# A change to a kernel

A Trainium2 kernel in raw Bass. Each change is traced through the code before it is run; then its result is given, and at the end why.

## The inputs

From the reference program:

~~~python
kernel_name = 'mk_dlrm_tower_d1_rec_r8_a25f33'
~~~

The reference program's inputs, by name, type and shape:

~~~text
dense_ctx: float32 [512, 16]
ids: int32 [512, 32]
tbl_0: float32 [125000, 64]
tbl_1: float32 [125000, 64]
tbl_2: float32 [125000, 64]
tbl_3: float32 [1250, 64]
tbl_4: float32 [1000, 64]
tbl_5: float32 [12500, 64]
tbl_6: float32 [12500, 64]
tbl_7: float32 [12500, 64]
tbl_8: float32 [1250, 64]
tbl_9: float32 [1250, 64]
tbl_10: float32 [1000, 64]
tbl_11: float32 [1250, 64]
tbl_12: float32 [1250, 64]
tbl_13: float32 [1000, 64]
tbl_14: float32 [1250, 64]
tbl_15: float32 [1250, 64]
tbl_16: float32 [1000, 64]
tbl_17: float32 [1250, 64]
tbl_18: float32 [1250, 64]
tbl_19: float32 [1000, 64]
tbl_20: float32 [1250, 64]
tbl_21: float32 [1250, 64]
tbl_22: float32 [1250, 64]
tbl_23: float32 [1250, 64]
tbl_24: float32 [1250, 64]
tbl_25: float32 [12500, 64]
tbl_26: float32 [1250, 64]
tbl_27: float32 [12500, 64]
tbl_28: float32 [12500, 64]
tbl_29: float32 [1250, 64]
tbl_30: float32 [12500, 64]
tbl_31: float32 [1250, 64]
W_top1: float32 [272, 512]
b_top1: float32 [512]
W_top2: float32 [512, 256]
b_top2: float32 [256]
W_top3: float32 [256, 1]
L0_rec_W0: float32 [128, 1024]
L0_rec_b0: float32 [128]
L0_rec_W1: float32 [128, 4096]
L0_rec_b1: float32 [128]
~~~

## The kernel

This version passes the check below.

~~~python
import concourse.bass as bass
from concourse import mybir
from contextlib import ExitStack
import numpy as np
B = 512
M = 32
D = 64
O = 128
HALF = M // 2
SHIFTS = 4
LAST = 4
QUART = HALF // 2
GRAM = QUART
OUTER, INNER, SQUARE, NEXT = 0, 16, 24, 32
NEAR = QUART * (QUART + 1) // 2
FAR = HALF
PAIRS = NEAR + 2 * FAR
COLS = PAIRS + GRAM + 1
VCOLS = NEAR + 1 + FAR
WIDE_Z = HALF + QUART
XS = QUART * WIDE_Z + QUART * HALF
UNIT = 32
SUB = UNIT // 2
GROUP = 8
UNITS = 4
CHUNK = UNIT * UNITS
CHUNKS = B // CHUNK
ALL = CHUNKS * UNITS
PER_GATHER = 128 // M
TILES = UNIT // PER_GATHER
NARROW = 2
BLOCKS = [(u, 2) for u in range(0, ALL - 2, 2)] + [(ALL - 2, 1), (ALL - 1, 1)]
TOP1, TOP2 = 512, 256
DENSE = 16
BANK = 512
W1_PARTS = (0, 2, 8, 16, 24, 32)
def build(nc, table, ids, base, w1t, w0p, w0x, w0g, cin_b, top1, top1d, top2, top3, b_top, dense, out):
    F32, I32 = mybir.dt.float32, mybir.dt.int32
    ALU, ACT = mybir.AluOpType, mybir.ActivationFunctionType
    with ExitStack() as ctx:
        def sb(name, cols, dt=F32):
            return ctx.enter_context(nc.sbuf_tensor(name, [128, cols], dt))
        def sem(name):
            return ctx.enter_context(nc.semaphore(name))
        def at(t, col, dims, part=0, parts=128):
            row = t[:, :].ap[0][0]
            return bass.AP(t[:, :].tensor, part * row + col, [[row, parts]] + dims)
        t_sb = sb("t_sb", 2 * COLS * CHUNK)
        coef = sb("coef", M * XS)
        coef_t_at = COLS * CHUNK
        rows = sb("rows", UNITS * TILES * D)
        prod = [sb(f"prod{n}", SUB // 2 * 4 * COLS) for n in range(4)]
        xx = [sb(f"xx{n}", SUB * M) for n in range(2)]
        w1_sb = sb("w1_sb", M * O)
        w0g_sb = sb("w0g_sb", GRAM * O)
        ident = sb("ident", 128)
        stack = [sb(f"stack{n}", UNIT * n) for n in (1, 2)]
        acc_sb = [sb(f"acc_sb{n}", 2 * O) for n in range(2)]
        hid1 = [sb(f"hid1_{n}", TOP1) for n in range(2)]
        hid2 = [sb(f"hid2_{n}", TOP2) for n in range(2)]
        y_sb = sb("y_sb", B)
        cin_bias = sb("cin_bias", 4)
        top_bias = sb("top_bias", 6)
        top3_sb = sb("top3_sb", 2)
        idx = sb("idx", ALL * TILES, I32)
        cross = coef
        near_in, far_in = 0, 2 * 4 * (NEAR + 1)
        cross_in = far_in + 2 * 2 * 4 * FAR
        base_in = cross_in + 2 * 4 * QUART * WIDE_Z
        ids_in = base_in + idx.shape[1]
        w0p_at = coef_t_at + 128 * VCOLS
        w0x_at = w0p_at + 2 * 4 * VCOLS
        top1_at, top1d_at = 0, 2 * TOP1
        top2_at = top1d_at + TOP1
        dense_at = top2_at + 4 * TOP2
        z_at = dense_at + B
        psum = ctx.enter_context(nc.psum_tensor("psum", [128, 8 * BANK], F32))
        def bank(n, col=0, cols=BANK, part=0, parts=128):
            return psum[part:part + parts, n * BANK + col:n * BANK + col + cols]
        XT = (0, 6)
        ACC = 1
        TG = 2
        TOP = 7
        ACC_BANK = [ACC] * (len(BLOCKS) - 2) + [TOP, XT[0]]
        Z_BANK = [TOP] * (len(BLOCKS) - 3) + [ACC, XT[1], XT[1]]
        C_BANKS = (TOP, ACC, TG, TG + 1)
        W_BANKS = (TG, TG + 1, TG + 2, TG + 3, ACC, TOP)
        ids_in_sb = sem("ids_in_sb")
        w0p_in_sb, w0x_in_sb = sem("w0p_in_sb"), sem("w0x_in_sb")
        w1_in_sb = [sem(f"w1_in_sb{n}") for n in range(len(W1_PARTS) - 1)]
        small_in_sb = sem("small_in_sb")
        top_in_sb = sem("top_in_sb")
        w0g_in_sb = sem("w0g_in_sb")
        idx_ready = sem("idx_ready")
        ident_zero, ident_ready = sem("ident_zero"), sem("ident_ready")
        gathered = [[sem(f"gathered{s}_{g}") for g in range(2)] for s in range(UNITS)]
        xt_done = sem("xt_done")
        xx_ready = sem("xx_ready")
        gram_ready = sem("gram_ready")
        prod_ready = sem("prod_ready")
        fills_ready = sem("fills_ready")
        w0_ready = sem("w0_ready")
        bias_ready = sem("bias_ready")
        t_done = sem("t_done")
        t_copied = [sem(f"t_copied{p}") for p in range(2)]
        packed = [sem(f"packed{b}") for b in range(len(BLOCKS))]
        block_done = sem("block_done")
        acc_copied = sem("acc_copied")
        z_done, z_copied = sem("z_done"), sem("z_copied")
        stack_ready = sem("stack_ready")
        u_done = sem("u_done")
        u_copied = [sem(f"u_copied{n}") for n in range(2)]
        fold_step = sem("fold_step")
        coef_tr = sem("coef_tr")
        coef_ready = [sem(f"coef_ready{n}") for n in range(2)]
        l1_done, l1_ready = sem("l1_done"), sem("l1_ready")
        l2_done, l2_ready = sem("l2_done"), sem("l2_ready")
        l3_done, l3_ready = sem("l3_done"), sem("l3_ready")
        stored = sem("stored")
        PAIR_BY = [int(x in (1, 4, 7, 10, 17, 20, 23)) for x in range(M)]
        CROSS_BY = [0] * M
        W_BY = PAIR_BY + CROSS_BY
        V_GROUPS = -(-VCOLS // 4)
        COPIER = [0] * 8 + [n % 2 for n in range(8, V_GROUPS)]
        FOLD_NEAR, FOLD_ALL = 10, 12
        TOP_DMAS = 6
        def wait(eng, s, n):
            if n > 0:
                eng.wait_ge(s, n)
        block = ctx.enter_context(nc.Block())
        def t_at(u):
            return u // UNITS % 2 * COLS * CHUNK + u % UNITS * UNIT
        def copier(group, p):
            return int(p == 1 and group % 2 == 1)
        def copied(n, groups):
            return sum(copier(i, p) == n if i // 4 >= NARROW else p == n == 0 for i in range(groups) for p in range(2))
        def transpose_rows(pe, u, g):
            pe.wait_ge(gathered[u % UNITS][g], 16 * TILES // 2 * (u // UNITS + 1))
            for ready in (xx_ready, prod_ready):
                wait(pe, ready, 2 * (u - 1) + g + 1)
            for t in range(TILES // 4):
                c = (u % UNITS * TILES + TILES // 2 * g + 2 * t) * D
                last = pe.matmul(bank(XT[g], 128 * t, 128), rows[:, c:c + 2 * D], ident[:, :],
                                 is_transpose=True, start=True, stop=True)
            last.then_inc(xt_done, 1)
        def narrow_group(pe, u, v):
            g = v // 2
            p, x0 = prod[2 * (u % 2) + g], g * SUB // 2 * M
            for n in range(GROUP // 2):
                j = GROUP // 2 * (v % 2) + n
                x = x0 + j * M
                for k in range(2):
                    for e in range(2):
                        y = (4 * j + 2 * k + e) * COLS
                        for r in range(2):
                            last = pe.matmul(bank(TG + 2 * (v % 2) + r, n * COLS, COLS, 32 * (2 * e + k), M),
                                             xx[u % 2][D * r:D * (r + 1), x:x + M],
                                             p[D * r:D * (r + 1), y:y + COLS], start=True, stop=True)
            return last
        def wide_group(pe, u, v):
            g = v // 2
            p, x0 = prod[2 * (u % 2) + g], g * SUB // 2 * M
            for n in range(2):
                for i in range(2):
                    j = 4 * (v % 2) + 2 * i + n
                    x, y = x0 + j * M, 4 * j * COLS
                    for k in range(2):
                        for r in range(2):
                            last = pe.matmul(bank(TG + 2 * (v % 2) + r, 2 * n * COLS, 2 * COLS, 32 * (2 * i + k), M),
                                             xx[u % 2][D * r:D * (r + 1), x:x + M],
                                             p[D * r:D * (r + 1), y + 2 * k * COLS:y + 2 * (k + 1) * COLS],
                                             start=True, stop=True)
            return last
        def t_group(pe, u, v):
            if v % 2 == 0:
                pe.wait_ge(gram_ready, 2 * u + v // 2 + 1)
                pe.wait_ge(prod_ready, 2 * u + v // 2 + 1)
            for n in range(2):
                wait(pe, t_copied[n], copied(n, 4 * u + v - 1))
            last = (narrow_group if u < NARROW else wide_group)(pe, u, v)
            last.then_inc(t_done, 1)
        def copy_t(eng, copy, n, u, v):
            if u == UNITS and v < 2:
                eng.wait_ge(coef_tr, V_GROUPS)
            if u >= 2 * UNITS:
                eng.wait_ge(block_done, (u - 2 * UNITS) // 2 + 1)
            eng.wait_ge(t_done, 4 * u + v + 1)
            if u < NARROW:
                src = at(psum, (TG + 2 * (v % 2)) * BANK, [[1, COLS], [BANK, 2], [COLS, GROUP // 2]])
                dst = at(t_sb, t_at(u) + v * GROUP // 2, [[CHUNK, COLS], [SUB, 2], [1, GROUP // 2]])
                copy(dst, src).then_inc(t_copied[n], 1)
            for p in range(2 if u >= NARROW else 0):
                if copier(4 * u + v, p) != n:
                    continue
                for e in range(2):
                    src = at(psum, (TG + 2 * (v % 2)) * BANK + e * COLS, [[1, COLS], [BANK, 2], [2 * COLS, 2]], D * p, D)
                    dst = at(t_sb, t_at(u) + v * GROUP + 4 * p, [[CHUNK, COLS], [2, 2], [1, 2]], D * e, D)
                    last = copy(dst, src)
                last.then_inc(t_copied[n], 1)
        def act_copy_t(act, u, v):
            copy_t(act, lambda o, i: act.activation(o, i, ACT.Copy), 0, u, v)
        def dve_copy_t(dve, u, v):
            copy_t(dve, dve.tensor_copy, 1, u, v)
        def act_xx(act, u, g):
            act.wait_ge(xt_done, 2 * u + g + 1)
            wait(act, t_done, 4 * (u - 2) + 2 * (g + 1))
            x0 = g * SUB // 2 * M
            act.activation(xx[u % 2][:, x0:x0 + SUB // 2 * M], bank(XT[g], 0, SUB // 2 * M), ACT.Copy).then_inc(xx_ready, 1)
        def act_gram(act, u, g):
            act.wait_ge(xx_ready, 2 * u + g + 1)
            wait(act, t_done, 4 * (u - 2) + 2 * (g + 1))
            src = at(xx[u % 2], g * SUB // 2 * M, [[GRAM, 2 * SUB], [1, GRAM]])
            dst = at(prod[2 * (u % 2) + g], PAIRS, [[COLS, 2 * SUB], [1, GRAM]])
            act.activation(dst, src, ACT.Copy).then_inc(gram_ready, 1)
        def products(dve, u, g):
            p, x, x0 = prod[2 * (u % 2) + g], xx[u % 2], g * SUB // 2 * M
            dve.wait_ge(xt_done, 2 * u + g + 1)
            dve.wait_ge(xx_ready, 2 * u + g + 1)
            wait(dve, t_done, 4 * (u - 2) + 2 * (g + 1))
            def pairs(col, out, first, a, second, b):
                return dve.tensor_tensor(at(p, col, out), at(psum, XT[g] * BANK + a, first), at(x, x0 + b, second), ALU.mult)
            pairs(OUTER, [[COLS, 2 * SUB], [4, 4], [1, 4]], [[QUART, 2 * SUB], [1, 4], [0, 4]], 0,
                  [[QUART, 2 * SUB], [0, 4], [1, 4]], 4)
            for n in range(2):
                pairs(INNER + 4 * n, [[COLS, 2 * SUB], [2, 2], [1, 2]], [[QUART, 2 * SUB], [1, 2], [0, 2]], 4 * n,
                      [[QUART, 2 * SUB], [0, 2], [1, 2]], 4 * n + 2)
            pairs(SQUARE, [[COLS, 2 * SUB], [1, QUART]], [[QUART, 2 * SUB], [1, QUART]], 0,
                  [[QUART, 2 * SUB], [1, QUART]], 0)
            pairs(NEXT, [[COLS, 2 * SUB], [1, 4]], [[QUART, 2 * SUB], [2, 4]], 0, [[QUART, 2 * SUB], [2, 4]], 1)
            for e in range(2):
                last = pairs(NEAR + e * COLS, [[2 * COLS, SUB], [QUART, 4], [1, QUART]],
                             [[HALF, SUB], [1, 4], [0, QUART]], 4 * e, [[HALF, SUB], [0, 4], [1, QUART]], QUART)
            last.then_inc(prod_ready, 1)
        Z_HALF, Z_QUART = (QUART, 0, 0, 0), (0, HALF, HALF, HALF)
        def w_bank_free(pe, n):
            if n >= len(W_BANKS):
                by = W_BY[n - len(W_BANKS)]
                pe.wait_ge(u_copied[by], W_BY[:n - len(W_BANKS) + 1].count(by))
        def pair_product(pe, x):
            if x in W1_PARTS:
                pe.wait_ge(w1_in_sb[W1_PARTS.index(x)], 16)
            if x == 0:
                pe.wait_ge(w0_ready, 1)
            w_bank_free(pe, x)
            pe.matmul(bank(W_BANKS[x % len(W_BANKS)], 0, 4 * VCOLS), w1_sb[:, x * O:(x + 1) * O],
                      at(t_sb, w0p_at + x // HALF * 4 * VCOLS, [[1, 4 * VCOLS]]),
                      start=True, stop=True).then_inc(u_done, 1)
        def cross_product(pe, x):
            if x == 0:
                pe.wait_ge(w0_ready, 2)
            w_bank_free(pe, M + x)
            q = x // QUART
            n, w = (M + x) % len(W_BANKS), w1_sb[:, x * O:(x + 1) * O]
            pe.matmul(bank(W_BANKS[n], 0, QUART * WIDE_Z), w,
                      at(t_sb, w0x_at + q * QUART * WIDE_Z, [[1, QUART * WIDE_Z]]), start=True, stop=True)
            pe.matmul(bank(W_BANKS[n], QUART * WIDE_Z, QUART * HALF), w,
                      at(t_sb, w0x_at + (q ^ 1) * QUART * WIDE_Z + Z_HALF[q ^ 1], [[WIDE_Z, QUART], [1, HALF]]),
                      start=True, stop=True).then_inc(u_done, 1)
        def copy_pairs(eng, copy, x):
            eng.wait_ge(u_done, x + 1)
            src = at(psum, W_BANKS[x % len(W_BANKS)] * BANK, [[VCOLS, 4], [1, VCOLS]])
            copy(at(t_sb, coef_t_at + x, [[M, 4], [128, VCOLS]]), src).then_inc(u_copied[PAIR_BY[x]], 1)
        def copy_cross(eng, copy, x):
            eng.wait_ge(u_done, M + x + 1)
            copy(cross[:, x * XS:(x + 1) * XS],
                 bank(W_BANKS[(M + x) % len(W_BANKS)], 0, XS)).then_inc(u_copied[CROSS_BY[x]], 1)
        def add_cross(dve, col, block, field, dims, x, src, src_dims):
            dst = coef_t_at + col * 128 + M * block + field
            return dve.tensor_tensor(at(t_sb, dst, dims), at(t_sb, dst, dims),
                                     at(cross, x * XS + src, src_dims), ALU.add)
        def near_parts(q):
            k, e = divmod(q, 2)
            if q in (0, 3):
                return [(0, QUART if q == 0 else 0, WIDE_Z)]
            return [(Z_HALF[q], HALF * (1 - k), HALF), (Z_QUART[q], HALF * k + QUART * (1 - e), QUART)]
        def fold_near(dve, q, second):
            YS, block, x = WIDE_Z, 2 * (q % 2) + q // 2, q * QUART
            for z, f, n in near_parts(q):
                def add(col, dims, x_n, y_n, strides):
                    return add_cross(dve, col, block, f, [[128 * d, c] for d, c in dims] + [[1, n]],
                                     x + x_n, y_n * YS + z, [[d, c] for d, (_, c) in zip(strides, dims)] + [[1, n]])
                add(OUTER, [(4, 4), (1, 4)], *((4, 0, (YS, XS)) if second else (0, 4, (XS, YS))))
                for m in (0, 4):
                    add(INNER + m, [(2, 2), (1, 2)], *((m + 2, m, (YS, XS)) if second else (m, m + 2, (XS, YS))))
                last = add(NEXT, [(1, 4)], *((1, 0) if second else (0, 1)), (2 * XS + 2 * YS,))
                if not second:
                    last = add(SQUARE, [(1, QUART)], 0, 0, (XS + YS,))
            last.then_inc(fold_step, 1)
        def fold_far(dve, k, second):
            for e in range(2):
                for half in range(2):
                    block, a = 2 * e + (k ^ half), QUART // 2 * e + 2 * half
                    if second:
                        x, src, dims = HALF * k + QUART, a * HALF, [[HALF, 2], [XS, QUART], [1, HALF]]
                    else:
                        x, src, dims = HALF * k + a, 0, [[XS, 2], [HALF, QUART], [1, HALF]]
                    last = add_cross(dve, NEAR + 1, block, HALF * (1 - k), [[QUART * 128, 2], [128, QUART], [1, HALF]],
                                     x, QUART * WIDE_Z + src, dims)
            last.then_inc(fold_step, 1)
        def copied_w(dve, x):
            for n in range(2):
                dve.wait_ge(u_copied[n], W_BY[:M + x].count(n))
        def transpose_coef(pe, n):
            if n == 0:
                pe.wait_ge(fold_step, FOLD_NEAR)
            if n == (NEAR + 1) // 4:
                pe.wait_ge(fold_step, FOLD_ALL)
            if n >= 4:
                pe.wait_ge(coef_ready[COPIER[n - 4]], COPIER[:n - 3].count(COPIER[n - 4]))
            for i in range(4 * n, min(4 * n + 4, VCOLS)):
                c = coef_t_at + i * 128
                last = pe.matmul(bank(C_BANKS[n % 4], (i - 4 * n) * 128, 128), t_sb[:, c:c + 128],
                                 ident[:, :], is_transpose=True, start=True, stop=True)
            last.then_inc(coef_tr, 1)
        def copy_coef(eng, copy, n):
            c = min(4, VCOLS - 4 * n) * O
            eng.wait_ge(coef_tr, n + 1)
            copy(coef[:, 4 * n * O:4 * n * O + c], bank(C_BANKS[n % 4], 0, c)).then_inc(coef_ready[COPIER[n]], 1)
        PARTS = (0, 13, 25, NEAR + 1, VCOLS)
        T_COL = [*range(NEAR), COLS - 1, *range(NEAR, NEAR + FAR)]
        def pack(sp, b):
            u, units = BLOCKS[b]
            for n in range(2):
                wait(sp, t_copied[n], copied(n, 4 * (u + units)))
            for e in range(2):
                for k in range(2):
                    dims = [[CHUNK, FAR], [1, units * UNIT]]
                    c, p = t_at(u) + NEAR * CHUNK, 2 * M * e + HALF * (1 - k)
                    sp.dma_start(at(t_sb, c, dims, p + M * (1 - k), HALF),
                                 at(t_sb, c + FAR * CHUNK, dims, p + M * k, HALF)).then_inc(packed[b], 16)
        def contract(pe, b, part):
            u, units = BLOCKS[b]
            if part == 0:
                for n in range(2):
                    wait(pe, t_copied[n], copied(n, 4 * (u + units)))
                if ACC_BANK[b] == ACC:
                    wait(pe, acc_copied, b)
                elif ACC_BANK[b] == TOP:
                    pe.wait_ge(z_copied, b - 1)
                for i in range(GRAM):
                    contract_tile(pe, b, i, GRAM, 0, PAIRS + i, w0g_sb[:, i * O:(i + 1) * O])
            if part == 3:
                pe.wait_ge(packed[b], 4 * 16)
            for i in range(PARTS[part], PARTS[part + 1]):
                last = contract_tile(pe, b, i, VCOLS, 1, T_COL[i], coef[:, i * O:(i + 1) * O])
            if part == 3:
                last.then_inc(block_done, 1)
        def contract_tile(pe, b, i, n, half, col, w):
            u, units = BLOCKS[b]
            width = units * UNIT
            places = 128 // width
            c, j = t_at(u) + col * CHUNK, i % places * width
            return pe.matmul(bank(ACC_BANK[b], half * O, O, j, width), t_sb[:, c:c + width], w,
                             start=i < places, stop=i >= n - places, tile_position=(0, j))
        def copy_acc(eng, copy, b):
            eng.wait_ge(block_done, b + 1)
            wait(eng, z_done, b - 1)
            copy(acc_sb[b % 2][:, :], bank(ACC_BANK[b], 0, 2 * O)).then_inc(acc_copied, 1)
        def z_out(b, n):
            width = BLOCKS[b][1] * UNIT
            return bank(Z_BANK[b], 2 * O + n * width, width)
        def sum_z(pe, b):
            if b == 0:
                pe.wait_ge(stack_ready, 2)
            pe.wait_ge(acc_copied, b + 1)
            if Z_BANK[b] == TOP:
                wait(pe, l3_ready, b // 2)
            if b > 0 and Z_BANK[b - 1] == Z_BANK[b]:
                pe.wait_ge(z_copied, b)
            for n in range(2):
                last = pe.matmul(z_out(b, n), acc_sb[b % 2][:, n * O:(n + 1) * O], stack[BLOCKS[b][1] - 1][:, :],
                                 start=True, stop=True)
            last.then_inc(z_done, 1)
        def copy_z(act, b):
            act.wait_ge(z_done, b + 1)
            u, units = BLOCKS[b]
            for n in range(2):
                last = act.activation(at(w1_sb, z_at + n * B + u * UNIT, [[1, units * UNIT]]), z_out(b, n),
                                      ACT.Identity, bias=cin_bias[:, 2 + n:3 + n])
            last.then_inc(z_copied, 1)
        END = CHUNKS - 1
        L1_LAST = [bank(TG + j, 0, CHUNK) for j in range(TOP1 // 128)]
        L2_LAST = [bank(XT[0], 0, CHUNK), bank(ACC, 0, CHUNK)]
        L3_LAST = bank(TG, 0, CHUNK, 0, 1)
        Z_BLOCKS = [sum(u < UNITS * (c + 1) for u, units in BLOCKS) for c in range(CHUNKS)]
        def l1_out(c, j):
            return L1_LAST[j] if c == END else bank(TOP, j * CHUNK, CHUNK)
        def l2_out(c, j):
            return L2_LAST[j] if c == END else bank(TOP, j * CHUNK, CHUNK)
        def l3_out(c):
            return L3_LAST if c == END else bank(TOP, 2 * CHUNK, CHUNK, 0, 1)
        def l1(pe, c):
            if c == 0:
                pe.wait_ge(top_in_sb, TOP_DMAS * 16)
            def dense_part(j):
                pe.matmul(l1_out(c, j), w1_sb[:, top1d_at + 128 * j:top1d_at + 128 * (j + 1)],
                          w1_sb[:, dense_at + c * CHUNK:dense_at + (c + 1) * CHUNK], start=True, stop=False)
            for j in range(TOP1 // 128 if c == END else 0):
                dense_part(j)
            pe.wait_ge(z_copied, Z_BLOCKS[c])
            for j in range(TOP1 // 128):
                if c < END:
                    dense_part(j)
                for n in range(2):
                    w, z = top1_at + n * TOP1 + 128 * j, z_at + n * B + c * CHUNK
                    last = pe.matmul(l1_out(c, j), w1_sb[:, w:w + 128], w1_sb[:, z:z + CHUNK], start=False, stop=(n == 1))
                if c == END or j == TOP1 // 128 - 1:
                    last.then_inc(l1_done, 1)
        def l1_relu(act, c):
            for j in range(TOP1 // 128):
                act.wait_ge(l1_done, c + 1 + (j if c == END else 0))
                act.activation(hid1[c % 2][:, j * CHUNK:(j + 1) * CHUNK], l1_out(c, j), ACT.Relu,
                               bias=top_bias[:, j:j + 1]).then_inc(l1_ready, 1)
        def l2(pe, c):
            for j in range(TOP2 // 128):
                for n in range(TOP1 // 128):
                    if j == 0 and (c == END or n == 0):
                        pe.wait_ge(l1_ready, TOP1 // 128 * c + (n + 1 if c == END else TOP1 // 128))
                    w = top2_at + n * TOP2 + 128 * j
                    last = pe.matmul(l2_out(c, j), w1_sb[:, w:w + 128], hid1[c % 2][:, n * CHUNK:(n + 1) * CHUNK],
                                     start=(n == 0), stop=(n == 3))
                if c == END or j == TOP2 // 128 - 1:
                    last.then_inc(l2_done, 1)
        def l2_relu(act, c):
            for j in range(TOP2 // 128):
                act.wait_ge(l2_done, c + 1 + (j if c == END else 0))
                act.activation(hid2[c % 2][:, j * CHUNK:(j + 1) * CHUNK], l2_out(c, j), ACT.Relu,
                               bias=top_bias[:, 4 + j:5 + j]).then_inc(l2_ready, 1)
        def l3(pe, c):
            for n in range(TOP2 // 128):
                if c == END or n == 0:
                    pe.wait_ge(l2_ready, TOP2 // 128 * c + (n + 1 if c == END else TOP2 // 128))
                last = pe.matmul(l3_out(c), top3_sb[:, n:n + 1], hid2[c % 2][:, n * CHUNK:(n + 1) * CHUNK],
                                 start=(n == 0), stop=(n == 1))
            last.then_inc(l3_done, 1)
        def copy_y(act, c):
            act.wait_ge(l3_done, c + 1)
            act.activation(y_sb[0:1, c * CHUNK:(c + 1) * CHUNK], l3_out(c), ACT.Copy).then_inc(l3_ready, 1)
        def top_step(u, n):
            c = (u - n) // UNITS
            return c if 0 <= c < END - 1 and u == UNITS * c + n else None
        @block.sync
        def _(sp):
            sp.dma_start(at(t_sb, ids_in, [[1, idx.shape[1]]]).bitcast(I32), ids).then_inc(ids_in_sb, 16)
            sp.dma_start(at(t_sb, near_in, [[1, cross_in - near_in]]), w0p).then_inc(w0p_in_sb, 16)
            for n, (x0, x1) in enumerate(zip(W1_PARTS, W1_PARTS[1:])):
                sp.dma_start(w1_sb[:, x0 * O:x1 * O], w1t[:, x0 * O:x1 * O]).then_inc(w1_in_sb[n], 16)
            sp.dma_start(at(t_sb, cross_in, [[1, base_in - cross_in]]), w0x).then_inc(w0x_in_sb, 16)
            sp.dma_start(cin_bias[:, 0:2], cin_b).then_inc(small_in_sb, 16)
            sp.dma_start(top_bias[:, :], b_top).then_inc(small_in_sb, 16)
            sp.dma_start(w0g_sb[:, :], w0g).then_inc(w0g_in_sb, 16)
            sp.wait_ge(u_done, 2 * M)
            sp.dma_start(top3_sb[:, :], top3).then_inc(top_in_sb, 16)
            pack(sp, 0)
            sp.wait_ge(t_done, 4 * 3)
            sp.dma_start(w1_sb[:, top1_at:top1_at + TOP1], top1[:, 0:TOP1]).then_inc(top_in_sb, 16)
            sp.wait_ge(t_done, 4 * 4)
            sp.dma_start(w1_sb[:, top1_at + TOP1:top1_at + 2 * TOP1], top1[:, TOP1:2 * TOP1]).then_inc(top_in_sb, 16)
            pack(sp, 1)
            sp.wait_ge(t_done, 4 * 5)
            sp.dma_start(w1_sb[:, top2_at:top2_at + 4 * TOP2], top2).then_inc(top_in_sb, 16)
            sp.wait_ge(t_done, 4 * 6)
            sp.dma_start(w1_sb[:, top1d_at:top1d_at + TOP1], top1d).then_inc(top_in_sb, 16)
            sp.dma_start(w1_sb[:, dense_at:dense_at + B], dense).then_inc(top_in_sb, 16)
            for b in range(2, len(BLOCKS)):
                pack(sp, b)
            sp.wait_ge(l3_ready, CHUNKS)
            sp.dma_start(out, y_sb[0:1, :]).then_inc(stored, 16)
            sp.wait_ge(stored, 16)
        @block.gpsimd
        def _(pool):
            pool.memset(ident[:, :], 0.0).then_inc(ident_zero, 1)
            pool.wait_ge(ident_zero, 1)
            pool.affine_select(out=ident[:, :], in_=ident[:, :], compare_op=ALU.not_equal, fill=1.0, base=0,
                               pattern=[[-1, 128]], channel_multiplier=1).then_inc(ident_ready, 1)
            pool.wait_ge(idx_ready, 1)
            for u in range(ALL):
                s = u % UNITS
                for n in range(TILES):
                    if u >= UNITS and n % (TILES // 2) == 0:
                        pool.wait_ge(xt_done, 2 * (u - UNITS) + n // (TILES // 2) + 1)
                    c = (s * TILES + n) * D
                    g = u * TILES + n
                    pool.indirect_dma_start(rows[:, c:c + D], None, table[:, :],
                                            bass.IndirectOffsetOnAxis(ap=idx[:, g:g + 1], axis=0))\
                        .then_inc(gathered[s][n // (TILES // 2)], 16)
        @block.tensor
        def _(pe):
            pe.wait_ge(ident_ready, 1)
            for n in range(10):
                pe.matmul(bank(TG, 0, 128), ident[:, :], ident[:, :], start=True, stop=True)
            for x in range(M):
                pair_product(pe, x)
                if x in (14, 27):
                    transpose_rows(pe, 0, (14, 27).index(x))
            for x in range(M):
                if x in (4, 13):
                    transpose_rows(pe, 1, (4, 13).index(x))
                cross_product(pe, x)
                if x in (22, 31):
                    transpose_rows(pe, 2, (22, 31).index(x))
            pe.wait_ge(u_copied[0], W_BY.count(0))
            pe.wait_ge(fills_ready, 1)
            for v in range(4):
                t_group(pe, 0, v)
            for n in range(V_GROUPS):
                if n == C_BANKS.index(TG):
                    pe.wait_ge(t_copied[0], copied(0, 3))
                transpose_coef(pe, n)
            for n in range(2):
                pe.wait_ge(coef_ready[n], COPIER.count(n))
            pe.wait_ge(w0g_in_sb, 16)
            for u in range(1, ALL):
                b = u // 2 - 1
                if u == ALL - 1:
                    contract(pe, b, 2)
                for g in range(2):
                    t_group(pe, u, 2 * g)
                    t_group(pe, u, 2 * g + 1)
                    if 2 < u + 1 < ALL:
                        transpose_rows(pe, u + 1, g)
                    if u < ALL - 1 and b >= 0:
                        contract(pe, b, 2 * (u % 2) + g)
                    if u == ALL - 1 and g == 0:
                        contract(pe, b, 3)
                        contract(pe, b + 1, 0)
                    if g == 0 and top_step(u, 7) is not None:
                        l1(pe, top_step(u, 7))
                    if g == 1 and top_step(u, 7) is not None:
                        l2(pe, top_step(u, 7))
                    if g == 0 and top_step(u, 8) is not None:
                        l3(pe, top_step(u, 8))
                if u % 2 == 0 and b >= 1:
                    sum_z(pe, b - 1)
            for part in range(1, 4):
                contract(pe, len(BLOCKS) - 2, part)
            sum_z(pe, len(BLOCKS) - 3)
            for part in range(4):
                contract(pe, len(BLOCKS) - 1, part)
            sum_z(pe, len(BLOCKS) - 2)
            l1(pe, END - 1)
            sum_z(pe, len(BLOCKS) - 1)
            l2(pe, END - 1)
            l1(pe, END)
            l3(pe, END - 1)
            l2(pe, END)
            l3(pe, END)
        @block.scalar
        def _(act):
            def plain(o, i):
                return act.activation(o, i, ACT.Copy)
            act.dma_start(at(t_sb, base_in, [[1, idx.shape[1]]]).bitcast(I32), base).then_inc(ids_in_sb, 16)
            for x in range(M):
                if x in (17, 30):
                    act_xx(act, 0, (17, 30).index(x))
                    act_gram(act, 0, (17, 30).index(x))
                if PAIR_BY[x] == 0:
                    copy_pairs(act, plain, x)
            for x in range(M):
                if x in (6, 15):
                    act_xx(act, 1, (6, 15).index(x))
                    act_gram(act, 1, (6, 15).index(x))
                copy_cross(act, plain, x)
            for g in range(2):
                act_copy_t(act, 0, 2 * g)
                act_copy_t(act, 0, 2 * g + 1)
                act_xx(act, 2, g)
                act_gram(act, 2, g)
            for n in range(V_GROUPS):
                if COPIER[n] == 0:
                    copy_coef(act, plain, n)
            act.wait_ge(bias_ready, 1)
            for u in range(1, ALL):
                if u % 2 == 0 and u >= 4:
                    copy_acc(act, plain, u // 2 - 2)
                for g in range(2):
                    act_copy_t(act, u, 2 * g)
                    act_copy_t(act, u, 2 * g + 1)
                    if 2 < u + 1 < ALL:
                        act_xx(act, u + 1, g)
                        act_gram(act, u + 1, g)
                    if g == 0 and top_step(u, 7) is not None:
                        l1_relu(act, top_step(u, 7))
                    if g == 1 and top_step(u, 7) is not None:
                        l2_relu(act, top_step(u, 7))
                    if g == 0 and top_step(u, 8) is not None:
                        copy_y(act, top_step(u, 8))
                if u % 2 == 0 and u >= 4:
                    copy_z(act, u // 2 - 2)
            copy_z(act, len(BLOCKS) - 3)
            copy_z(act, len(BLOCKS) - 2)
            l1_relu(act, END - 1)
            copy_z(act, len(BLOCKS) - 1)
            l2_relu(act, END - 1)
            l1_relu(act, END)
            copy_y(act, END - 1)
            l2_relu(act, END)
            copy_y(act, END)
        @block.vector
        def _(dve):
            dve.wait_ge(ids_in_sb, 32)
            n = idx.shape[1]
            dve.tensor_tensor(idx[:, :], at(t_sb, ids_in, [[1, n]]).bitcast(I32),
                              at(t_sb, base_in, [[1, n]]).bitcast(I32), ALU.add).then_inc(idx_ready, 1)
            dve.wait_ge(w0p_in_sb, 16)
            for n, c, w, by in ((NEAR + 1, 0, near_in, 0), (FAR, NEAR + 1, far_in, 4 * FAR)):
                size = 4 * n * (2 if by else 1)
                last = dve.tensor_tensor(at(t_sb, w0p_at + c, [[4 * VCOLS, 2], [VCOLS, 4], [1, n]]),
                                         at(t_sb, w, [[by, 2], [n, 4], [1, n]]),
                                         at(t_sb, w + size, [[by, 2], [n, 4], [1, n]]), ALU.add)
            last.then_inc(w0_ready, 1)
            for n in range(8):
                last = dve.memset(at(prod[n // 2], COLS * (1 + SUB * (n % 2)) - 1, [[COLS, SUB]]), 1.0)
            last.then_inc(fills_ready, 1)
            dve.wait_ge(fills_ready, 1)
            for x in range(M):
                if PAIR_BY[x] == 1:
                    copy_pairs(dve, dve.tensor_copy, x)
                if x == 10:
                    dve.wait_ge(w0x_in_sb, 16)
                    n = 4 * QUART * WIDE_Z
                    dve.tensor_tensor(at(t_sb, w0x_at, [[1, n]]), at(t_sb, cross_in, [[1, n]]),
                                      at(t_sb, cross_in + n, [[1, n]]), ALU.add).then_inc(w0_ready, 1)
                    products(dve, 0, 0)
            products(dve, 0, 1)
            dve.wait_ge(ident_ready, 1)
            dve.tensor_tensor(stack[1][:, :], ident[:, 0:2 * UNIT], ident[:, 2 * UNIT:4 * UNIT], ALU.add)\
                .then_inc(stack_ready, 1)
            products(dve, 1, 0)
            dve.wait_ge(stack_ready, 1)
            dve.tensor_tensor(stack[0][:, :], stack[1][:, 0:UNIT], stack[1][:, UNIT:2 * UNIT], ALU.add)\
                .then_inc(stack_ready, 1)
            dve.wait_ge(small_in_sb, 32)
            dve.tensor_scalar(cin_bias[:, 2:4], cin_bias[:, 0:2], float(D), None, ALU.mult).then_inc(bias_ready, 1)
            copied_w(dve, QUART)
            fold_near(dve, 0, False)
            dve.wait_ge(fold_step, 1)
            fold_near(dve, 0, True)
            products(dve, 1, 1)
            copied_w(dve, 2 * QUART)
            fold_near(dve, 1, False)
            dve.wait_ge(fold_step, 3)
            fold_near(dve, 1, True)
            fold_far(dve, 0, False)
            dve.wait_ge(fold_step, 5)
            fold_far(dve, 0, True)
            copied_w(dve, 3 * QUART)
            fold_near(dve, 2, False)
            dve.wait_ge(fold_step, 7)
            fold_near(dve, 2, True)
            copied_w(dve, 4 * QUART)
            fold_near(dve, 3, False)
            dve.wait_ge(fold_step, 9)
            fold_near(dve, 3, True)
            fold_far(dve, 1, False)
            dve.wait_ge(fold_step, 11)
            fold_far(dve, 1, True)
            products(dve, 2, 0)
            for n in range(V_GROUPS):
                if COPIER[n] == 1:
                    copy_coef(dve, dve.tensor_copy, n)
            products(dve, 2, 1)
            for u in range(1, ALL):
                if u == ALL - 1:
                    dve_copy_t(dve, u, 1)
                    copy_acc(dve, dve.tensor_copy, len(BLOCKS) - 3)
                    dve_copy_t(dve, u, 3)
                for g in range(2 if u < ALL - 1 else 0):
                    if u >= NARROW:
                        dve_copy_t(dve, u, 2 * g + 1)
                    if 2 < u + 1 < ALL:
                        products(dve, u + 1, g)
            for b in range(len(BLOCKS) - 2, len(BLOCKS)):
                copy_acc(dve, dve.tensor_copy, b)
def _near():
    out = np.zeros((2, 2, NEAR, 2), np.int64)
    for e in range(2):
        for k in range(2):
            at = [(a, 4 + b) for a in range(4) for b in range(4)]
            at += [(4 * n + a, 4 * n + 2 + b) for n in range(2) for a in range(2) for b in range(2)]
            at += [(h, h) for h in range(QUART)] + [(2 * h, 2 * h + 1) for h in range(4)]
            out[e, k] = np.array(at) + HALF * k + QUART * e
    return out.reshape(4, NEAR, 2)
def _far():
    out = np.zeros((2, 2, 2, FAR, 2), np.int64)
    for x_half in range(2):
        k = 1 - x_half
        for e in range(2):
            for half in range(2):
                a = QUART // 2 * e + 2 * half
                out[x_half, e, k ^ half] = [(HALF * k + a + m // QUART, HALF * k + QUART + m % QUART) for m in range(FAR)]
    return out.reshape(2, 4, FAR, 2)
def _cross():
    out = np.zeros((4, QUART, WIDE_Z, 2), np.int64)
    for q in range(4):
        other = [HALF * (1 - q // 2) + n for n in range(HALF)]
        near = [(q ^ 1) * QUART + n for n in range(QUART)]
        for y in range(QUART):
            out[q, y] = [(q * QUART + y, z) for z in (near + other if q == 0 else other + near)]
    return out
def kernel(**inputs):
    import concourse.bacc as bacc
    from concourse import mybir as _mybir
    from concourse.bass_utils import run_bass_kernel_spmd
    a = {name: np.asarray(x) for name, x in inputs.items()}
    tables = [a[f"tbl_{f}"] for f in range(M)]
    starts = np.cumsum([0] + [t.shape[0] for t in tables])[:-1].astype(np.int32)
    ids = np.concatenate([
        a["ids"][:NARROW * UNIT].reshape(NARROW, 2, TILES // 2, PER_GATHER, M).transpose(3, 4, 0, 2, 1).reshape(128, -1),
        a["ids"][NARROW * UNIT:].reshape(-1, TILES // 2, 2, 2, 2, M).transpose(2, 4, 5, 0, 1, 3).reshape(128, -1)], axis=1)
    base = np.ascontiguousarray(np.broadcast_to(np.tile(starts, PER_GATHER)[:, None], ids.shape))
    w0 = a["L0_rec_W0"].reshape(O, M, M)
    w1 = a["L0_rec_W1"].reshape(O, M, O)
    def both(at):
        return np.stack([w0[:, at[..., 0], at[..., 1]], w0[:, at[..., 1], at[..., 0]]], axis=1)
    near = _near()
    w0n = np.zeros((O, 2, 4, NEAR + 1), w0.dtype)
    w0n[..., :NEAR] = both(near)
    w0n[:, 1, :, :NEAR][:, near[..., 0] == near[..., 1]] = 0
    w0n[:, 0, 0, NEAR] = a["L0_rec_b0"]
    w0p = np.concatenate([w0n.reshape(O, -1), both(_far()).reshape(O, -1)], axis=1)
    w0x = both(_cross())
    w0g = w0.reshape(O, M, 2, 2, GRAM).transpose(3, 2, 1, 4, 0).reshape(128, GRAM * O)
    arrays = {
        "table": np.concatenate(tables, axis=0),
        "ids": ids,
        "base": base,
        "w1t": w1.transpose(2, 1, 0).reshape(O, M * O),
        "w0p": w0p,
        "w0x": w0x.reshape(O, -1),
        "w0g": w0g,
        "cin_b": np.stack([a["L0_rec_b0"], a["L0_rec_b1"]], axis=1),
        "top1": a["W_top1"][:2 * O].reshape(2, O, TOP1).transpose(1, 0, 2).reshape(O, -1),
        "top1d": np.pad(a["W_top1"][2 * O:], ((0, 128 - DENSE), (0, 0))),
        "top2": a["W_top2"].reshape(4, 128, TOP2).transpose(1, 0, 2).reshape(128, -1),
        "top3": a["W_top3"].reshape(2, 128).T,
        "b_top": np.concatenate([a["b_top1"].reshape(4, 128), a["b_top2"].reshape(2, 128)], axis=0).T,
        "dense": np.pad(a["dense_ctx"].T, ((0, 128 - DENSE), (0, 0))),
    }
    arrays = {name: np.ascontiguousarray(x) for name, x in arrays.items()}
    nc = bacc.Bacc("TRN2", target_bir_lowering=False, num_devices=1)
    args = [nc.dram_tensor(name, x.shape, _mybir.dt.from_np(x.dtype), kind="ExternalInput").ap()
            for name, x in arrays.items()]
    out = nc.dram_tensor("out", (4, B // 4), _mybir.dt.float32, kind="ExternalOutput").ap()
    build(nc, *args, out)
    r = run_bass_kernel_spmd(nc, [arrays], core_ids=[0])
    return r.results[0]["out"].reshape(B, 1)
~~~

## The check

Each version is built for the chip and then run in the instruction-level simulator with its race detector on. The run must end, and the outputs must be finite and agree with the reference within bounds. A version can fail by a data race, a semaphore race, a deadlock, NaN or inf, wrong values, a read of memory that it has not written, or a refusal by the build. The simulator fills memory that was never written with NaN and refuses most reads of bytes that still belong to an earlier tile.

## Change 1, to the kernel above

~~~diff
--- before.py
+++ after.py
@@ -81,8 +81,7 @@
         ACC = 1
         TG = 2
         TOP = 7
-        ACC_BANK = [ACC] * (len(BLOCKS) - 2) + [TOP, XT[0]]
-        Z_BANK = [TOP] * (len(BLOCKS) - 3) + [ACC, XT[1], XT[1]]
+        Z_BANK = TOP
         C_BANKS = (TOP, ACC, TG, TG + 1)
         W_BANKS = (TG, TG + 1, TG + 2, TG + 3, ACC, TOP)
         ids_in_sb = sem("ids_in_sb")
@@ -131,7 +130,7 @@
         def t_at(u):
             return u // UNITS % 2 * COLS * CHUNK + u % UNITS * UNIT
         def copier(group, p):
-            return int(p == 1 and group % 2 == 1)
+            return int(p == 1 and group % 2 == 1 and group != 4 * (ALL - 1) + 1)
         def copied(n, groups):
             return sum(copier(i, p) == n if i // 4 >= NARROW else p == n == 0 for i in range(groups) for p in range(2))
         def transpose_rows(pe, u, g):
@@ -179,6 +178,9 @@
                 wait(pe, t_copied[n], copied(n, 4 * u + v - 1))
             last = (narrow_group if u < NARROW else wide_group)(pe, u, v)
             last.then_inc(t_done, 1)
+        def t_half(pe, u, g):
+            t_group(pe, u, 2 * g)
+            t_group(pe, u, 2 * g + 1)
         def copy_t(eng, copy, n, u, v):
             if u == UNITS and v < 2:
                 eng.wait_ge(coef_tr, V_GROUPS)
@@ -333,10 +335,7 @@
             if part == 0:
                 for n in range(2):
                     wait(pe, t_copied[n], copied(n, 4 * (u + units)))
-                if ACC_BANK[b] == ACC:
-                    wait(pe, acc_copied, b)
-                elif ACC_BANK[b] == TOP:
-                    pe.wait_ge(z_copied, b - 1)
+                wait(pe, acc_copied, b)
                 for i in range(GRAM):
                     contract_tile(pe, b, i, GRAM, 0, PAIRS + i, w0g_sb[:, i * O:(i + 1) * O])
             if part == 3:
@@ -350,23 +349,21 @@
             width = units * UNIT
             places = 128 // width
             c, j = t_at(u) + col * CHUNK, i % places * width
-            return pe.matmul(bank(ACC_BANK[b], half * O, O, j, width), t_sb[:, c:c + width], w,
+            return pe.matmul(bank(ACC, half * O, O, j, width), t_sb[:, c:c + width], w,
                              start=i < places, stop=i >= n - places, tile_position=(0, j))
         def copy_acc(eng, copy, b):
             eng.wait_ge(block_done, b + 1)
             wait(eng, z_done, b - 1)
-            copy(acc_sb[b % 2][:, :], bank(ACC_BANK[b], 0, 2 * O)).then_inc(acc_copied, 1)
+            copy(acc_sb[b % 2][:, :], bank(ACC, 0, 2 * O)).then_inc(acc_copied, 1)
         def z_out(b, n):
             width = BLOCKS[b][1] * UNIT
-            return bank(Z_BANK[b], 2 * O + n * width, width)
+            return bank(Z_BANK, 2 * O + n * width, width)
         def sum_z(pe, b):
             if b == 0:
                 pe.wait_ge(stack_ready, 2)
             pe.wait_ge(acc_copied, b + 1)
-            if Z_BANK[b] == TOP:
-                wait(pe, l3_ready, b // 2)
-            if b > 0 and Z_BANK[b - 1] == Z_BANK[b]:
-                pe.wait_ge(z_copied, b)
+            wait(pe, l3_ready, min(b // 2, END))
+            wait(pe, z_copied, b)
             for n in range(2):
                 last = pe.matmul(z_out(b, n), acc_sb[b % 2][:, n * O:(n + 1) * O], stack[BLOCKS[b][1] - 1][:, :],
                                  start=True, stop=True)
@@ -436,6 +433,7 @@
         def copy_y(act, c):
             act.wait_ge(l3_done, c + 1)
             act.activation(y_sb[0:1, c * CHUNK:(c + 1) * CHUNK], l3_out(c), ACT.Copy).then_inc(l3_ready, 1)
+        EVEN = 12
         def top_step(u, n):
             c = (u - n) // UNITS
             return c if 0 <= c < END - 1 and u == UNITS * c + n else None
@@ -510,20 +508,14 @@
             for n in range(2):
                 pe.wait_ge(coef_ready[n], COPIER.count(n))
             pe.wait_ge(w0g_in_sb, 16)
-            for u in range(1, ALL):
+            for u in range(1, EVEN):
                 b = u // 2 - 1
-                if u == ALL - 1:
-                    contract(pe, b, 2)
                 for g in range(2):
-                    t_group(pe, u, 2 * g)
-                    t_group(pe, u, 2 * g + 1)
-                    if 2 < u + 1 < ALL:
+                    t_half(pe, u, g)
+                    if u > 1:
                         transpose_rows(pe, u + 1, g)
-                    if u < ALL - 1 and b >= 0:
+                    if b >= 0:
                         contract(pe, b, 2 * (u % 2) + g)
-                    if u == ALL - 1 and g == 0:
-                        contract(pe, b, 3)
-                        contract(pe, b + 1, 0)
                     if g == 0 and top_step(u, 7) is not None:
                         l1(pe, top_step(u, 7))
                     if g == 1 and top_step(u, 7) is not None:
@@ -532,19 +524,46 @@
                         l3(pe, top_step(u, 8))
                 if u % 2 == 0 and b >= 1:
                     sum_z(pe, b - 1)
-            for part in range(1, 4):
-                contract(pe, len(BLOCKS) - 2, part)
-            sum_z(pe, len(BLOCKS) - 3)
+            t_half(pe, 12, 0)
+            sum_z(pe, 4)
+            contract(pe, 5, 0)
+            transpose_rows(pe, 13, 0)
+            l3(pe, 1)
+            t_half(pe, 12, 1)
+            contract(pe, 5, 1)
+            contract(pe, 5, 2)
+            transpose_rows(pe, 13, 1)
+            t_half(pe, 13, 0)
+            contract(pe, 5, 3)
+            transpose_rows(pe, 14, 0)
+            sum_z(pe, 5)
+            t_half(pe, 13, 1)
+            l1(pe, 2)
+            transpose_rows(pe, 14, 1)
+            t_half(pe, 14, 0)
+            contract(pe, 6, 0)
+            contract(pe, 6, 1)
+            transpose_rows(pe, 15, 0)
+            t_half(pe, 14, 1)
+            l2(pe, 2)
+            contract(pe, 6, 2)
+            transpose_rows(pe, 15, 1)
+            t_half(pe, 15, 0)
+            contract(pe, 6, 3)
+            l3(pe, 2)
             for part in range(4):
-                contract(pe, len(BLOCKS) - 1, part)
-            sum_z(pe, len(BLOCKS) - 2)
-            l1(pe, END - 1)
-            sum_z(pe, len(BLOCKS) - 1)
-            l2(pe, END - 1)
-            l1(pe, END)
-            l3(pe, END - 1)
-            l2(pe, END)
-            l3(pe, END)
+                contract(pe, 7, part)
+            t_half(pe, 15, 1)
+            sum_z(pe, 6)
+            contract(pe, 8, 0)
+            contract(pe, 8, 1)
+            sum_z(pe, 7)
+            contract(pe, 8, 2)
+            contract(pe, 8, 3)
+            sum_z(pe, 8)
+            l1(pe, 3)
+            l2(pe, 3)
+            l3(pe, 3)
         @block.scalar
         def _(act):
             def plain(o, i):
@@ -570,15 +589,19 @@
                 if COPIER[n] == 0:
                     copy_coef(act, plain, n)
             act.wait_ge(bias_ready, 1)
-            for u in range(1, ALL):
+            def copies(u, g):
+                act_copy_t(act, u, 2 * g)
+                act_copy_t(act, u, 2 * g + 1)
+            def fields_in(u, g):
+                act_xx(act, u, g)
+                act_gram(act, u, g)
+            for u in range(1, EVEN):
                 if u % 2 == 0 and u >= 4:
                     copy_acc(act, plain, u // 2 - 2)
                 for g in range(2):
-                    act_copy_t(act, u, 2 * g)
-                    act_copy_t(act, u, 2 * g + 1)
-                    if 2 < u + 1 < ALL:
-                        act_xx(act, u + 1, g)
-                        act_gram(act, u + 1, g)
+                    copies(u, g)
+                    if u > 1:
+                        fields_in(u + 1, g)
                     if g == 0 and top_step(u, 7) is not None:
                         l1_relu(act, top_step(u, 7))
                     if g == 1 and top_step(u, 7) is not None:
@@ -587,15 +610,35 @@
                         copy_y(act, top_step(u, 8))
                 if u % 2 == 0 and u >= 4:
                     copy_z(act, u // 2 - 2)
-            copy_z(act, len(BLOCKS) - 3)
-            copy_z(act, len(BLOCKS) - 2)
-            l1_relu(act, END - 1)
-            copy_z(act, len(BLOCKS) - 1)
-            l2_relu(act, END - 1)
-            l1_relu(act, END)
-            copy_y(act, END - 1)
-            l2_relu(act, END)
-            copy_y(act, END)
+            copy_acc(act, plain, 4)
+            copies(12, 0)
+            copy_z(act, 4)
+            fields_in(13, 0)
+            copy_y(act, 1)
+            copies(12, 1)
+            fields_in(13, 1)
+            copies(13, 0)
+            copy_acc(act, plain, 5)
+            fields_in(14, 0)
+            copy_z(act, 5)
+            copies(13, 1)
+            fields_in(14, 1)
+            l1_relu(act, 2)
+            copies(14, 0)
+            fields_in(15, 0)
+            copies(14, 1)
+            l2_relu(act, 2)
+            fields_in(15, 1)
+            copies(15, 0)
+            copy_acc(act, plain, 6)
+            copy_y(act, 2)
+            copies(15, 1)
+            copy_z(act, 6)
+            copy_z(act, 7)
+            copy_z(act, 8)
+            l1_relu(act, 3)
+            l2_relu(act, 3)
+            copy_y(act, 3)
         @block.vector
         def _(dve):
             dve.wait_ge(ids_in_sb, 32)
@@ -660,18 +703,15 @@
                 if COPIER[n] == 1:
                     copy_coef(dve, dve.tensor_copy, n)
             products(dve, 2, 1)
-            for u in range(1, ALL):
-                if u == ALL - 1:
-                    dve_copy_t(dve, u, 1)
-                    copy_acc(dve, dve.tensor_copy, len(BLOCKS) - 3)
-                    dve_copy_t(dve, u, 3)
-                for g in range(2 if u < ALL - 1 else 0):
+            for u in range(1, ALL - 1):
+                for g in range(2):
                     if u >= NARROW:
                         dve_copy_t(dve, u, 2 * g + 1)
-                    if 2 < u + 1 < ALL:
+                    if u > 1:
                         products(dve, u + 1, g)
-            for b in range(len(BLOCKS) - 2, len(BLOCKS)):
-                copy_acc(dve, dve.tensor_copy, b)
+            copy_acc(dve, dve.tensor_copy, 7)
+            dve_copy_t(dve, ALL - 1, 3)
+            copy_acc(dve, dve.tensor_copy, 8)
 def _near():
     out = np.zeros((2, 2, NEAR, 2), np.int64)
     for e in range(2):
~~~

### Trace

1. Hunks in order.
 - `ACC_BANK` and `Z_BANK` lists go; accumulation always uses `ACC` (bank 1) and z sums always use `TOP` (bank 7).
 - `copier` sends group 4*15+1 = 61, p = 1 to copier 0 instead of 1.
 - `t_half` wraps two `t_group` calls.
 - `contract` waits `acc_copied >= b` for every b; `contract_tile`, `copy_acc` and `z_out` use the fixed banks.
 - `sum_z` waits `l3_ready` at `min(b // 2, END)` and `z_copied` at b, for every b.
 - `EVEN = 12` is added; the PE and ACT loops stop at u = 11 and an explicit order follows for u = 12..15.
 - The DVE loop runs u = 1..14, then `copy_acc(7)`, `dve_copy_t(15, 3)`, `copy_acc(8)`.

2. Constants. ALL = 16, CHUNKS = 4, END = 3. BLOCKS has b = 0..6 at u = 0, 2, ..., 12 with 2 units, b = 7 at (14, 1) and b = 8 at (15, 1). `Z_BLOCKS` = 2, 4, 6, 9.

3. Does the shortened loop drop anything? For u = 1..11, `if u > 1` equals `2 < u + 1 < ALL`, and `b >= 0` equals the old condition since u < 15. `top_step(u, 7)` gives c = 0 at u = 7 and c = 1 at u = 11. `top_step(u, 8)` gives c = 0 at u = 8; its next hit, c = 1, is at u = 12. At u = 11, (11 - 8)//4 = 0, but u is not 8, so it returns None. The loop therefore issues `l1(0)`, `l2(0)`, `l3(0)`, `l1(1)` and `l2(1)`. `l3(1)` is left to the explicit tail.

4. `sum_z` in the loop. It runs at even u with b >= 1: u = 4 gives `sum_z(0)`, u = 6 gives 1, u = 8 gives 2, u = 10 gives 3. Their `l3_ready` waits are 0, 0, 1, 1. At u = 8 the PE issues `l3(0)` at g = 0 and `sum_z(2)` at the end of the unit. ACT's u = 8 body reaches `copy_y(0)` at g = 0, before `copy_z(2)`. The value 1 is reachable, so the first trips hold.

5. `copied` and the changed `copier`. Both derive from one function, so the counts agree. For group 61 ACT now copies p = 0 and p = 1, and DVE no longer calls `dve_copy_t(dve, ALL - 1, 1)`. Group 63 keeps p = 1 on DVE through `dve_copy_t(dve, ALL - 1, 3)`. No copy is lost.

6. Entry to the tail on PE. Block 4 was contracted at u = 10 (parts 0, 1) and u = 11 (parts 2, 3), so `block_done` reaches 5. ACT's first tail line is `copy_acc(act, plain, 4)`: it waits `block_done >= 5` and `z_done >= 3`. `sum_z(0..3)` give `z_done` = 4, so this passes and `acc_copied` becomes 5.
 PE's `t_half(pe, 12, 0)` needs the fields of unit 12, transposed and multiplied during u = 11, and earlier copies. DVE's `dve_copy_t(12, 1)` needs `block_done >= (12 - 8)//2 + 1 = 3`. These are all available.

7. `sum_z(pe, 4)`, the second tail item on PE. Its lines are:
 - `pe.wait_ge(acc_copied, b + 1)`: 5, met.
 - `wait(pe, l3_ready, min(b // 2, END))`: min(2, 3) = 2.
 - `wait(pe, z_copied, b)`: 4.
 Who brings `l3_ready` to 2? The only increment is in `copy_y`, one per call. `copy_y(0)` ran at u = 8, so the value is 1. The second is `copy_y(act, 1)`, whose first line is `act.wait_ge(l3_done, c + 1)`, that is 2. `l3_done` is incremented only by `l3`; so far `l3(0)` gave 1. The second `l3` is `l3(pe, 1)`.

8. Where does `l3(pe, 1)` stand? The tail reads `t_half(pe, 12, 0)`, `sum_z(pe, 4)`, `contract(pe, 5, 0)`, `transpose_rows(pe, 13, 0)`, `l3(pe, 1)`. It is behind `sum_z(pe, 4)` on the same PE stream. The wait belongs to PE's instruction stream, and the Trainium skill (TensorE page) gives the only reordering there as pulling LDWEIGHTS ahead; MATMULs stay in program order. So `l3(1)` cannot run before the wait passes.

9. Could the wait be skipped? The helper skips only n <= 0; here n = 2. Could some other code run `l3(1)` earlier? Step 3 shows the loop does not. In the earlier version `l3(1)` ran at g = 0 of u = 12 and `sum_z(4)` at that unit's end, which satisfied the same count of 2; the new order reverses them.

10. ACT's side confirms it. After `copies(act 12, 0)` comes `copy_z(act, 4)`, which waits `z_done >= 5`, the increment inside the blocked `sum_z(4)`. `copy_y(act, 1)` lies behind that too. PE waits for ACT's `copy_y(1)`, ACT waits for PE's `sum_z(4)`, and even without ACT's order `l3_done` = 2 is unreachable. DVE then stalls: the `t_done` of `t_half(12, 1)` and `xt_done` of unit 13 never arrive. Sync stalls in a later `pack`.

11. Would a race be met earlier? For u <= 11 the banks equal the old ones: `ACC` for b <= 4, `TOP` for z of b <= 4, with the same waits. In the tail before the stop, `t_half(12, 0)` writes banks 2..5 under `t_copied` waits, and `copy_acc(4)` reads bank 1 after `block_done` 5. Nothing new overlaps there.

12. Remaining places, briefly. `sum_z(5)` also asks 2, and `sum_z(6)`, `(7)` and `(8)` ask 3, 3 and 4//1 reduced by min: 8//2 = 4 becomes 3. `l3(2)` precedes them with `copy_y(2)` before `copy_z(6)` on ACT, so those would close. `copy_acc` order on ACT 4, 5, 6 then DVE 7, 8 is gated by `block_done`. No new operand has an illegal memory or shape, so a build refusal for operands is not seen.

13. Weighing. The one certain fault, on every schedule, is the wait `l3_ready >= 2` in `sum_z(4)` ahead of `l3(1)` on PE. No earlier fault appears. The forecast is that the run stops with PE in `sum_z(4)` and ACT in `copy_z(4)`: a deadlock.

Verdict before the run: it deadlocks (chance of passing: 2 in 100).

### Result

The version deadlocked.

~~~text
DeadlockException: Deadlock detected!
simulate(): machine quiescent with 7 timeline(s) still parked — deadlock:
  Core 0: PE waits for ACT, ACT waits for PE.
  Core 0: PE is stuck at I-2373 (EventSemaphore, just before kernel.py:368): l3_ready (Sem158) is 1 and must be >= 2. ACT I-3562 (Activation, kernel.py:435) would add 1, but comes 6 instructions after I-3553, where ACT is stuck; 2 more instructions would add to it.
  Core 0: ACT is stuck at I-3553 (Activation, kernel.py:375): z_done (Sem143) is 4 and must be >= 5. PE I-2375 (Matmult, kernel.py:368) would add 1, but comes 2 instructions after I-2373, where PE is stuck; 4 more instructions would add to it.
  Core 0: DVE is stuck at I-4170 (EventSemaphore, just before kernel.py:223): xt_done (Sem122) is 26 and must be >= 27. PE I-2404 (Matmult, kernel.py:142) would add 1, but comes 27 instructions after I-2373, where PE is stuck; 5 more instructions would add to it.
  Core 0: PL is stuck at I-4272 (EventSemaphore, just after kernel.py:482): barrier_Pool_Activation_PE_DVE_SP_gather (Sem96) is 0 and must be >= 4. ACT I-4263 (Drain, just after kernel.py:435) would add 1, but comes 112 instructions after I-3553, where ACT is stuck; 3 more instructions would add to it.
  Core 0: SP is stuck at I-110 (EventSemaphore, just before kernel.py:331): t_copied0 (Sem130) is 71 and must be >= 80. ACT I-3566 (Activation, kernel.py:203) would add 1, but comes 9 instructions after I-3553, where ACT is stuck; 21 more instructions would add to it.
~~~

## Trying a fix

Steps 7 to 10 found this: PE's `l3_ready` (1, needs 2) is the wait in `sum_z(pe, 4)`; ACT's `z_done` (4, needs 5) is `copy_z(act, 4)`. Both streams need the swap, `l3(pe, 1)` and `copy_y(act, 1)` first; the wait protects `TOP`.

~~~diff
--- before.py
+++ after.py
@@ -526,8 +526,8 @@
                     sum_z(pe, b - 1)
             t_half(pe, 12, 0)
+            l3(pe, 1)
             sum_z(pe, 4)
             contract(pe, 5, 0)
             transpose_rows(pe, 13, 0)
-            l3(pe, 1)
             t_half(pe, 12, 1)
             contract(pe, 5, 1)
@@ -613,7 +613,7 @@
             copy_acc(act, plain, 4)
             copies(12, 0)
+            copy_y(act, 1)
             copy_z(act, 4)
             fields_in(13, 0)
-            copy_y(act, 1)
             copies(12, 1)
             fields_in(13, 1)
~~~

`l3(pe, 1)` needs only `l2_ready` 4, which `l2_relu(act, 1)` supplies at u = 11. `copy_y(act, 1)` then brings `l3_ready` to 2, so `sum_z(pe, 4)` passes and `copy_z(act, 4)` follows. No wait or count changes. The risk is a fault in the rest of the tail that never ran; recounting `z_copied`, `acc_copied`, `block_done` and `t_copied` through block 8 finds no other cycle and no unguarded reuse of `TOP` or `ACC`. Chance of passing: 93 in 100.

The patched version passed the check.

The run confirms that both moves together end the deadlock and that the rest of the tail finishes with right values, in the simulator only, since the patched version was not run on a chip. Neither move was run alone. The patch cures: both waits stay. Given up: `contract(pe, 5, 0)` and `transpose_rows(pe, 13, 0)` now follow `l3(pe, 1)`, with no PE work between it and `sum_z(pe, 4)`. No other place needs mending.

## Why change 1 failed

A wait cannot be met by work that depends on a later call in its own stream: that follows from the code. Before change 1, `l3` and `copy_y` came ahead of `sum_z` and `copy_z` within u = 12. The wait is a real guard: `z_out(4, n)` overwrites columns 256 to 383 of `TOP`, where `l3_out(1)` lies. A chip would hang too: the Trainium skill's page on debugging hangs lists unsatisfiable semaphore waits.

The trace in hindsight. The forecast was right. Steps 7, 8 and 10 decided it, and they hold against the code and the message. Step 12 went over the later tail only briefly, and the failing run never reached it. The patched version keeps those lines and runs to the end, which settles that doubt for the simulator only.

To carry over. When a loop's last trips are unrolled into a hand-written order, evaluate each counted wait with its number and find the call that supplies the last increment. If that call is in the same stream, it must come earlier; if it is on another engine, neither it nor any call it depends on, through a wait or through its place in a stream, may stand behind the wait.
